# A change to a kernel

A Trainium2 kernel in Tile for eight cores. Each change is traced through the code before it is run; then its result is given, and at the end why.

## The inputs

From the reference program:

~~~python
kernel_name = 'mk_recurrent_d1_jaxref_r8_fec977'
~~~

The reference program's inputs, by name, type and shape, before any split over the cores:

~~~text
L0_attn_x: bfloat16 [1, 2048, 128]
L0_attn_Wq: bfloat16 [128, 128]
L0_attn_Wk: bfloat16 [128, 128]
L0_attn_Wv: bfloat16 [128, 128]
L0_attn_Wo: bfloat16 [128, 128]
L0_attn_gamma: bfloat16 [128]
L0_attn_beta: bfloat16 [128]
L0_ffn_ln1_w: bfloat16 [128]
L0_ffn_ln2_w: bfloat16 [128]
L0_ffn_Wq: bfloat16 [128, 128]
L0_ffn_bq: bfloat16 [128]
L0_ffn_Wk: bfloat16 [128, 32]
L0_ffn_bk: bfloat16 [32]
L0_ffn_Wv: bfloat16 [128, 32]
L0_ffn_bv: bfloat16 [32]
L0_ffn_qn_w: bfloat16 [8]
L0_ffn_kn_w: bfloat16 [8]
L0_ffn_Wg: bfloat16 [8, 8]
L0_ffn_bg: bfloat16 [8]
L0_ffn_Wo: bfloat16 [128, 128]
L0_ffn_bo: bfloat16 [128]
L0_ffn_Wr: bfloat16 [128, 8]
L0_ffn_br: bfloat16 [8]
L0_ffn_W1: bfloat16 [8, 128, 512]
L0_ffn_b1: bfloat16 [8, 512]
L0_ffn_W2: bfloat16 [8, 256, 128]
L0_ffn_b2: bfloat16 [8, 128]
~~~

## The kernel

This version passes the check below. Parts that the changes do not touch are left out, as marked.

~~~python
import numpy as np
import ml_dtypes
import concourse.bass as bass
from concourse import mybir
from contextlib import ExitStack
F32 = mybir.dt.float32
BF16 = mybir.dt.bfloat16
I32 = mybir.dt.int32
U32 = mybir.dt.uint32
ALU = mybir.AluOpType
ACTF = mybir.ActivationFunctionType
AX = mybir.AxisListType
ET = mybir.EngineType
SC = float(1.0 / np.sqrt(8.0))
BIG = 3.0e38
VORD = [0, 1, 15, 2, 14, 3, 13, 4, 12, 5, 11, 6, 10, 7, 9, 8]
VPOS = {kt: i for i, kt in enumerate(VORD)}
NA = 4
def input_shard_spec():
    return {}
def _tables():
    p = np.arange(128)
    r = p % 32
    cm = np.zeros((128, 8), np.float32)
    cm[:, 0] = r // 8 == 0
    cm[:, 1] = r // 8 == 1
    cm[:, 2] = (r == 16) | (r == 17)
    iota8 = np.broadcast_to(np.arange(8, dtype=np.float32), (128, 8))
    hm16 = (p[:, None] // 8 == np.arange(16)[None, :]).astype(np.float32)
    ident = np.eye(128, dtype=np.float32)
    cf = np.concatenate([cm, iota8, hm16, ident], 1).astype(np.float32)
    inv = 1.0 / 10000.0 ** (np.arange(0, 8, 2, dtype=np.float32) / 8)
    t = np.arange(2048, dtype=np.float32)
    fr = np.outer(t, inv.astype(np.float32)).astype(np.float32)
    cos, sin = np.cos(fr).astype(np.float32), np.sin(fr).astype(np.float32)
    cos8 = np.concatenate([cos, cos], 1)
    sin8 = np.concatenate([-sin, sin], 1)
    rep = (p[None, :] % 8 == np.arange(8)[:, None]).astype(np.float32)
    pc = np.zeros((8, 128, 80), np.float32)
    for c in range(8):
        for e in range(2):
            tt = 8 * (128 * e + p) + c
            pc[c, :, 8 * e : 8 * e + 8] = cos8[tt]
            pc[c, :, 16 + 8 * e : 24 + 8 * e] = sin8[tt]
            tt = 256 * c + 128 * e + p
            pc[c, :, 48 + 8 * e : 56 + 8 * e] = cos8[tt]
            pc[c, :, 64 + 8 * e : 72 + 8 * e] = sin8[tt]
        pc[c, :, 32:48] = p[:, None] <= 8 * np.arange(16)[None, :] + c
    return cf, ident, rep, pc
# ... lines 50 to 52 left out
    ch = []
# ... lines 54 to 65 left out
def _paired(nk, t0, q0, U):
    W = 16 * nk
# ... lines 68 to 75 left out
def seg_chunks(kind):
    if kind == "A":
        return _pack(_paired(16, 0, 0, 2))
    if kind == "F0":
        return _pack(_paired(8, 0, 0, 4))
    units = [[dict(u=(0, k), g=g, U=4, w=128, pieces=[(k, 128, 128, 0, False)]) for g in range(4)] for k in range(8)]
    return _pack(units + _paired(8, 8, 128, 4))
def kernel(tc, ins, outs):
# ... lines 84 to 91 left out
    I = lambda n: ins["L0_" + n]
    x2 = I("attn_x")[:, :, :].rearrange("o t d -> (o t) d")
    V, S, G, PE = nc.vector, nc.scalar, nc.gpsimd, nc.tensor
    with ExitStack() as st:
        cp = st.enter_context(tc.sbuf_pool(name="cp", bufs=1))
        wp = st.enter_context(tc.sbuf_pool(name="wp", bufs=2))
        pp = st.enter_context(tc.sbuf_pool(name="pp", bufs=7))
        sp = st.enter_context(tc.psum_pool(name="sp", bufs=2))
        mp = st.enter_context(tc.psum_pool(name="mp", bufs=1))
        ap_ = st.enter_context(tc.psum_pool(name="accp", bufs=1))
        st.enter_context(tc.manual_schedule(engines={ET.PE}))
        S.preload_act_table_set("natural_log_exp_and_others")
        T = lambda shape, dt, name: cp.tile(shape, dt, name=name)
        pid = nc.sync.partition_id()
        xk = T([128, 2, 128], BF16, "xk")
        xc = x2.rearrange("(c e p) d -> c p e d", c=8, p=128)
        nc.sync.dma_start(out=xk[:], in_=xc[bass.ds(pid, 1)].rearrange("o p e d -> (o p) e d"))
        xl = T([128, 2, 128], BF16, "xl")
        x8 = x2.rearrange("(e p c) d -> c p e d", c=8, p=128)
        nc.sync.dma_start(out=xl[:], in_=x8[bass.ds(pid, 1)].rearrange("o p e d -> (o p) e d"))
        pc = T([128, 80], F32, "pc")
        nc.sync.dma_start(out=pc[:], in_=pc_d[bass.ds(pid, 1)].rearrange("o p f -> (o p) f"))
        def ld(q, shape, dt, name, src):
            t = T(shape, dt, name)
            q.dma_start(out=t[:], in_=src)
            return t
        idb = ld(S, [128, 128], BF16, "idb", id_d[:, :])
        wk_ = ld(S, [128, 128], BF16, "wk_", I("attn_Wk")[:, :])
        wq_ = ld(S, [128, 128], BF16, "wq_", I("attn_Wq")[:, :])
        cf = ld(S, [128, cf_np.shape[1]], F32, "cf", cf_d[:, :])
        wf = T([128, 192], BF16, "wf")
        nc.sync.dma_start(out=wf[:, 0:128], in_=I("ffn_Wq")[:, :])
        nc.sync.dma_start(out=wf[:, 128:160], in_=I("ffn_Wk")[:, :])
        nc.sync.dma_start(out=wf[:, 160:192], in_=I("ffn_Wv")[:, :])
        wv_ = ld(nc.sync, [128, 128], BF16, "wv_", I("attn_Wv")[:, :])
        ln1 = ld(G, [128, 1], BF16, "ln1", I("ffn_ln1_w")[:].unsqueeze(1))
        bqkv = T([128, 192], BF16, "bqkv")
        G.dma_start(out=bqkv[:, 0:128], in_=I("ffn_bq")[:].partition_broadcast(128))
        G.dma_start(out=bqkv[:, 128:160], in_=I("ffn_bk")[:].partition_broadcast(128))
        G.dma_start(out=bqkv[:, 160:192], in_=I("ffn_bv")[:].partition_broadcast(128))
        qn = ld(nc.sync, [128, 8], BF16, "qn", I("ffn_qn_w")[:].partition_broadcast(128))
        kn = ld(nc.sync, [128, 8], BF16, "kn", I("ffn_kn_w")[:].partition_broadcast(128))
        bone, bm0, bm1 = cf[:, 2:3], cf[:, 0:1], cf[:, 1:2]
# ... lines 135 to 138 left out
        V.memset(eps[:, 2:3], 1e-11)
        eps5, eps6, eps11 = eps[:, 0:1], eps[:, 1:2], eps[:, 2:3]
        wkT = T([128, 2, 4, 32], BF16, "wkT")
        wqT = T([128, 2, 4, 32], BF16, "wqT")
        V.memset(wkT[:], 0.0)
        V.memset(wqT[:], 0.0)
        qtok = T([128, 2, 4, 4, 32], BF16, "qtok")
        ktok = T([128, 2, 4, 32], BF16, "ktok")
        V.memset(qtok[:], 0.0)
# ... lines 148 to 151 left out
        VA = T([128, 16, 16, 9], BF16, "VA")
        VF = T([128, 16, 4, 9], BF16, "VF")
        V.memset(VA[:, :, :, 8:9], 1.0)
        onesm = T([128, 128], BF16, "onesm")
# ... lines 156 to 158 left out
        def layernorm(x, nm):
            mv = T([128, 2, 2], F32, "mv" + nm)
            rs = T([128, 2], F32, "rs" + nm)
            o = T([128, 2, 128], BF16, "xn" + nm)
            st6 = wp.tile([128, 2, 6], F32, name="st6", tag="st6")
            for e in range(2):
                V.bn_stats(st6[:, e, :], x[:, e, :])
                V.bn_aggr(mv[:, e, :], st6[:, e, :])
            l5 = wp.tile([128, 2], F32, name="l5", tag="l5")
            l6 = wp.tile([128, 2], F32, name="l6", tag="l6")
            r1 = T([128, 2], F32, "r1" + nm)
            S.activation(l5[:], mv[:, :, 1], ACTF.Ln, bias=eps5)
            S.activation(rs[:], l5[:], ACTF.Exp, scale=-0.5)
            S.activation(l6[:], mv[:, :, 1], ACTF.Ln, bias=eps11, scale=1.0 + 1e-6)
            for e in range(2):
                V.tensor_scalar(o[:, e, :], x[:, e, :], mv[:, e, 0:1], rs[:, e : e + 1], ALU.subtract, ALU.mult)
            V.tensor_tensor(l5[:], l5[:], l6[:], ALU.subtract)
            S.activation(r1[:], l5[:], ACTF.Exp, scale=0.5)
            return mv, rs, o, r1
        mvk, rsk, xnk, r1k = layernorm(xk, "k")
        ps0 = sp.tile([128, 3, 512], F32, name="ps0", tag="s")
        ps1 = sp.tile([128, 3, 512], F32, name="ps1", tag="s")
        wps = ps0[:, 0, :].bitcast(BF16)
        PE.transpose(wps[:, 0:128], wk_[:], idb[:])
        PE.transpose(wps[:, 128:256], wq_[:], idb[:])
        S.copy(wkT[:, :, :, 0:16], wps[:, 0:128].rearrange("c (g p x) -> c p g x", g=4, p=2))
        S.copy(wqT[:, :, :, 0:16], wps[:, 128:256].rearrange("c (g p x) -> c p g x", g=4, p=2))
        xnTk = T([128, 256], BF16, "xnTk")
        xnTq = T([128, 256], BF16, "xnTq")
        K0L = T([128, 256], BF16, "K0L")
        K1L = T([128, 260], BF16, "K1L")
        QA = T([128, 2, 2, 256], BF16, "QA")
        psK, psQ = ps0[:, 1, :], ps0[:, 2, :]
        flat = lambda t, p: t[:, p].rearrange("c g x -> c (g x)")
        pt = ps1[:, 0, 0:256].bitcast(BF16)
        for e in range(2):
            PE.transpose(pt[:, 128 * e : 128 * e + 128], xnk[:, e, :], idb[:])
        V.tensor_copy(xnTk[:], pt[:, 0:256])
        PE.matmul(psK[:, 0:256], flat(wkT, 0), xnTk[:], start=True, stop=True)
        V.tensor_scalar(K0L[:], psK[:, 0:256], bone, None, ALU.add)
        mvl, rsl, xnq, r1q = layernorm(xl, "q")
        wfs = T([128, 192], BF16, "wfs")
        V.tensor_scalar(wfs[:], wf[:], ln1[:], None, ALU.mult)
        psf = ps1[:, 1, 0:384].rearrange("p (e f) -> p e f", e=2)
        for e in range(2):
            PE.matmul(psf[:, e, 128:192], xnTk[:, 128 * e : 128 * e + 128], wfs[:, 128:192], start=True, stop=True)
        for e in range(2):
            PE.transpose(pt[:, 256 + 128 * e : 384 + 128 * e], xnq[:, e, :], idb[:])
        S.copy(xnTq[:], pt[:, 256:512])
        PE.matmul(psQ[:, 0:256], flat(wqT, 0), xnTq[:], start=True, stop=True)
        S.activation(QA[:, 0, 0, :], psQ[:, 0:256], ACTF.Copy, scale=bm0)
        S.activation(QA[:, 0, 1, :], psQ[:, 0:256], ACTF.Copy, scale=bm1)
        xnG = T([128, 8, 256], BF16, "xnG")
        K0G = T([128, 8, 256], BF16, "K0G")
        K1G = T([128, 8, 260], BF16, "K1G")
        kfG = T([128, 8, 256], BF16, "kfG")
        ALLG = [list(range(8))]
        with tc.collective(replica_groups=ALLG, shared_outs=[xnG[:], K0G[:]], sems=2) as cc:
            cc.remote_dma_broadcast_einops(K0G[:], K0L[:], remote_sem=cc.sems[0], repeat="R p f -> S p R f")
            cc.remote_dma_broadcast_einops(xnG[:], xnTk[:], remote_sem=cc.sems[1], repeat="R p f -> S p R f")
            cc.wait_inc(cc.sems[0], 16, acquire=[K0G[:]])
            cc.wait_inc(cc.sems[1], 16, acquire=[xnG[:]])
        for e in range(2):
            PE.matmul(psf[:, e, 0:128], xnTq[:, 128 * e : 128 * e + 128], wfs[:, 0:128], start=True, stop=True)
        psKQ = ap_.tile([128, 512], F32, name="psKQ", tag="acc")
        PE.matmul(psKQ[:, 0:256], flat(wkT, 1), xnTk[:], start=True, stop=True)
        PE.matmul(psKQ[:, 256:512], flat(wqT, 1), xnTq[:], start=True, stop=True)
        pwv = ps1[:, 2, 0:64].bitcast(BF16)
        wvT = T([128, 128], BF16, "wvT")
        PE.transpose(pwv, wv_[:], idb[:])
        S.copy(wvT[:].rearrange("p (h d) -> p h d", d=8), pwv.rearrange("p (d h) -> p h d", h=16))
        qkv = T([128, 2, 192], F32, "qkv")
        for r1, cols in ((r1k, slice(128, 192)), (r1q, slice(0, 128))):
            for e in range(2):
                V.scalar_tensor_tensor(
                    qkv[:, e, cols], psf[:, e, cols], r1[:, e : e + 1], bqkv[:, cols], ALU.mult, ALU.add
                )
        G.memset(K1L[:, 256:260], 0.0)
        def rope(eng, lo, hi, co):
            H = (hi - lo) // 8
            n = 2 * H * 8
            t1 = wp.tile([128, 256], F32, name=f"rt1{lo}", tag=f"rt1{lo}")
            t2 = wp.tile([128, 256], F32, name=f"rt2{lo}", tag=f"rt2{lo}")
            ms = wp.tile([128, 32], F32, name=f"ms{lo}", tag=f"ms{lo}")
            sv = qkv[:, :, lo:hi].rearrange("p e (h d) -> p e h d", d=8)
            v4 = lambda t: t[:, 0:n].rearrange("p (e h d) -> p e h d", e=2, d=8)
            cb = pc[:, co : co + 16].rearrange("p (e d) -> p e d", e=2).unsqueeze(2).to_broadcast([128, 2, H, 8])
            sb = pc[:, co + 16 : co + 32].rearrange("p (e d) -> p e d", e=2).unsqueeze(2).to_broadcast([128, 2, H, 8])
            eng.tensor_tensor(v4(t1), sv, cb, ALU.mult)
            eng.tensor_tensor(v4(t2)[:, :, :, 0:4], sv[:, :, :, 4:8], sb[:, :, :, 0:4], ALU.mult)
            eng.tensor_tensor(v4(t2)[:, :, :, 4:8], sv[:, :, :, 0:4], sb[:, :, :, 4:8], ALU.mult)
            eng.tensor_tensor(t1[:, 0:n], t1[:, 0:n], t2[:, 0:n], ALU.add)
            eng.tensor_tensor(t2[:, 0:n], t1[:, 0:n], t1[:, 0:n], ALU.mult)
            V.tensor_reduce(ms[:, 0 : 2 * H], t2[:, 0:n].rearrange("p (a d) -> p a d", d=8), AX.X, ALU.add)
            S.activation(ms[:, 0 : 2 * H], ms[:, 0 : 2 * H], ACTF.Ln, bias=eps6, scale=0.125)
            S.activation(ms[:, 0 : 2 * H], ms[:, 0 : 2 * H], ACTF.Exp, scale=-0.5)
            return v4(t1), ms[:, 0 : 2 * H].rearrange("p (e h) -> p e h", e=2)
        k1, kms = rope(V, 128, 160, 48)
        V.tensor_copy(ktok[:, :, :, 8:16], qkv[:, :, 160:192].rearrange("p e (g d) -> p e g d", d=8))
        V.tensor_tensor(ktok[:, :, :, 0:8], k1, kms.unsqueeze(3).to_broadcast([128, 2, 4, 8]), ALU.mult)
        kfl = T([128, 256], BF16, "kfl")
        mask = T([128, 16], BF16, "mask")
        G.tensor_copy(mask[:], pc[:, 32:48])
        q1, qms = rope(V, 0, 128, 0)
        V.tensor_scalar(K1L[:, 0:256], psKQ[:, 0:256], bone, None, ALU.add)
        V.tensor_scalar(QA[:, 1, 0, :], psKQ[:, 256:512], bm0, None, ALU.mult)
        V.tensor_scalar(QA[:, 1, 1, :], psKQ[:, 256:512], bm1, None, ALU.mult)
        qkw = T([128, 8], F32, "qkw")
        G.tensor_tensor(qkw[:], qn[:], kn[:], ALU.mult)
        q1f = q1.rearrange("p e h d -> p (e h) d")
        V.tensor_tensor(q1f, q1f, qkw[:].unsqueeze(1).to_broadcast([128, 32, 8]), ALU.mult)
        for e in range(2):
            V.tensor_tensor(
                qtok[:, e, :, :, 0:8].rearrange("p j g d -> p g j d"),
                q1[:, e].rearrange("p (g j) d -> p g j d", g=4),
                qms[:, e].rearrange("p (g j) -> p g j", g=4).unsqueeze(3).to_broadcast([128, 4, 4, 8]),
                ALU.mult,
            )
        QF = T([128, 4, 256], BF16, "QF")
        def f_k():
            ps = mp.tile([128, 256], BF16, name="pkf", tag="m")
            for e in range(2):
                PE.transpose(ps[:, 128 * e : 128 * e + 128], ktok[:, e].rearrange("p g x -> p (g x)"), idb[:])
            V.tensor_copy(kfl[:], ps[:])
            with tc.collective(replica_groups=ALLG, shared_outs=[kfG[:], K1G[:]], sems=2) as cc:
                cc.remote_dma_broadcast_einops(kfG[:], kfl[:], remote_sem=cc.sems[0], repeat="R p f -> S p R f")
                cc.remote_dma_broadcast_einops(K1G[:], K1L[:], remote_sem=cc.sems[1], repeat="R p f -> S p R f")
                cc.wait_inc(cc.sems[0], 16, acquire=[kfG[:]])
                cc.wait_inc(cc.sems[1], 16, acquire=[K1G[:]])
        def f_q():
            ps = mp.tile([128, 4, 256], BF16, name="pqf", tag="m")
            for j in range(4):
                for e in range(2):
                    PE.transpose(ps[:, j, 128 * e : 128 * e + 128], qtok[:, e, j].rearrange("p g x -> p (g x)"), idb[:])
            V.tensor_copy(QF[:], ps[:])
        def f_v(half):
            ps = mp.tile([128, 8, 128], BF16, name="pvf", tag="m")
            for i in range(8):
                kt = 8 * half + i
                PE.transpose(ps[:, i, :], kfG[:, kt // 2, 128 * (kt % 2) : 128 * (kt % 2) + 128], idb[:])
            V.tensor_copy(
                VF[:, 8 * half : 8 * half + 8], ps[:].rearrange("p k (g x) -> p k g x", g=4)[:, :, :, 8:17]
            )
        def a_v(b):
            ps = mp.tile([128, 4, 128], F32, name="pva", tag="m")
            for i in range(4):
                kt = VORD[4 * b + i]
                PE.matmul(ps[:, i, :], xnG[:, kt // 2, 128 * (kt % 2) : 128 * (kt % 2) + 128], wvT[:], start=True, stop=True)
            V.tensor_copy(VA[:, 4 * b : 4 * b + 4, :, 0:8], ps[:].rearrange("p k (h d) -> p k h d", d=8))
# ... lines 308 to 319 left out
        b2 = ld(nc.sync, [8, 128], BF16, "b2", I("ffn_b2")[:, :])
# ... lines 321 to 323 left out
        w2 = T([128, 2, 8, 128], BF16, "w2")
        def big_loads():
            G.tensor_copy(w1[0:1, 0, 0:1], kfG[0:1, 7, 0:1])
            G.tensor_copy(w2[0:1, 0, 0, 0:1], kfG[0:1, 7, 0:1])
            nc.sync.dma_start(out=w1[:], in_=I("ffn_W1")[:, :, :].rearrange("e d f -> d e f"))
            for c in range(2):
                nc.sync.dma_start(
                    out=w2[:, c], in_=I("ffn_W2")[:, 128 * c : 128 * c + 128, :].rearrange("e p d -> p e d")
                )
        woC = T([128, 128], BF16, "woC")
        bW = T([128, 128], F32, "bW")
# ... lines 335 to 338 left out
        def prep_a():
            ps = mp.tile([128, 128], BF16, name="pwo", tag="m")
            PE.transpose(ps[:], wo_[:], idb[:])
            woS = T([128, 128], BF16, "woS")
            woT = T([128, 128], BF16, "woT")
            V.tensor_scalar(woS[:], ps[:], gam[:], None, ALU.mult)
            V.tensor_copy(woT[:], ps[:])
            betb = T([128, 128], BF16, "betb")
            G.tensor_copy(betb[:], bet[:].to_broadcast([128, 128]))
            def more():
                ps2 = mp.tile([128, 2, 128], F32, name="pwc", tag="m")
                PE.matmul(ps2[:, 0, :], onesm[:], woS[:], start=True, stop=True)
                PE.matmul(ps2[:, 1, :], betb[:], woT[:], start=True, stop=True)
                V.tensor_tensor(woC[:], woS[:], ps2[:, 0, :], ALU.subtract)
                V.tensor_copy(bW[:], ps2[:, 1, :])
            return more
        def prep_f():
            pg = mp.tile([128, 9], F32, name="pg", tag="m")
# ... lines 357 to 368 left out
        OA = T([128, 2, 128], BF16, "OA")
        OF = T([128, 2, 128], F32, "OF")
# ... lines 371 to 373 left out
        items = [(si, ch) for si, (_, _, chs) in enumerate(segs) for ch in chs]
        NI = len(items)
        seg0 = [sum(len(c) for _, _, c in segs[:i]) for i in range(len(segs) + 1)]
        Pt, pst = {}, {}
        def poff(ch, b):
            return sum(x["U"] * x["w"] for x in ch[:b])
        def scores(idx):
            si, ch = items[idx]
            br_, p, _ = segs[si]
            if br_ == "A":
                kG, Q = (K0G if p == 0 else K1G), QA[:, p]
            else:
                kG, Q = kfG, QF[:]
            pst[idx] = ps = sp.tile([128, 3, 512], F32, name="ps", tag="s")
            todo = []
            for b, bk in enumerate(ch):
                rows = slice(32 * bk["g"], 32 * bk["g"] + 32)
                U, w = bk["U"], bk["w"]
                pv = ps[:, b, 0 : U * w].rearrange("p (u c) -> p u c", u=U)
                for i, (kt, q0, n, off, _) in enumerate(bk["pieces"]):
                    todo.append((i, pv[:, :, off : off + n], rows, kt, q0, n))
            for _, o, rows, kt, q0, n in sorted(todo, key=lambda x: x[0]):
                PE.matmul(
                    o, kG[rows, kt // 2, 128 * (kt % 2) : 128 * (kt % 2) + 128], Q[rows, :, q0 : q0 + n],
                    start=True, stop=True,
                )
        def expo(idx):
            si, ch = items[idx]
            ps = pst.pop(idx)
            Pt[idx] = P = pp.tile([128, 1536], BF16, name="P", tag="P")
            tot = poff(ch, len(ch))
            if all(bk["U"] * bk["w"] == 256 for bk in ch):
                iv, ov = ps[:, 0 : len(ch), 0:256], P[:, 0:tot].rearrange("p (b c) -> p b c", c=256)
            else:
                iv, ov = ps[:].rearrange("p b c -> p (b c)")[:, 0:tot], P[:, 0:tot]
            S.activation(ov, iv, ACTF.Exp, scale=SC)
            b0 = 0
            while b0 < len(ch):
                b1_ = b0
                while b1_ < len(ch) and ch[b1_]["u"] == ch[b0]["u"]:
                    b1_ += 1
                bk = ch[b0]
                nu = (b1_ - b0) * bk["U"]
                v = P[:, poff(ch, b0) : poff(ch, b1_)].rearrange("p (u c) -> p u c", c=bk["w"])
                for _, _, _, off, diag in bk["pieces"]:
                    if diag:
                        vv = v[:, :, off : off + 16]
                        V.scalar_tensor_tensor(
                            vv, vv, BIG, mask[:].unsqueeze(1).to_broadcast([128, nu, 16]), ALU.min, ALU.mult
                        )
                b0 = b1_
# ... lines 425 to 433 left out
        def av(ui):
            _, si, blocks = units[ui]
            br_, p, _ = segs[si]
            if si not in acc_of:
                acc_of[si] = ap_.tile([128, 512], F32, name="acc", tag="acc")
# ... lines 439 to 464 left out
        def finish(si):
# ... lines 466 to 471 left out
            ot = wp.tile([128, 512], dt_, name="ot" + br_, tag="ot" + br_)
# ... lines 473 to 479 left out
            def trans():
                po = mp.tile([128, 4, 4, 32], dt_, name="po", tag="m")
# ... lines 482 to 485 left out
                rc = wp.tile([128, 4, 4], F32, name="rc", tag="rc")
# ... lines 487 to 500 left out
        g_sb = T([128, 2, 128], F32, "g_sb")
        xb = T([128, 2, 128], F32, "xb")
        def post(e):
            L = {}
            W = lambda shape, dt, name: wp.tile(shape, dt, name=name, tag=name)
            def gate_t():
                ps = mp.tile([128, 128], F32, name="pT", tag="m")
                PE.transpose(ps[:], OF[:, e, :], idf)
                L["oTb"] = oTb = W([128, 128], BF16, "oTb")
                L["oT"] = oT = W([128, 128], F32, "oT")
                V.tensor_copy(oTb[:], ps[:])
                V.tensor_copy(oT[:], ps[:])
            def gate():
                ps = mp.tile([128, 128], F32, name="pgt", tag="m")
                PE.matmul(ps[:], bd[:].rearrange("p h d -> p (h d)"), L["oTb"][:], start=True, stop=True)
                eg = W([128, 128], F32, "eg")
                S.activation(eg[:], ps[:], ACTF.Exp, bias=nbg[:], scale=-1.0)
                V.tensor_scalar(eg[:], eg[:], 1.0, None, ALU.add)
                go = W([128, 128], F32, "go")
                V.reciprocal(eg[:], eg[:])
                V.tensor_tensor(go[:], L["oT"][:], eg[:], ALU.mult)
                L["gh"] = gh = W([128, 128], BF16, "gh")
                L["gl"] = gl = W([128, 128], BF16, "gl")
                V.tensor_copy(gh[:], go[:])
                V.tensor_tensor(gl[:], go[:], gh[:], ALU.subtract)
            def wo():
                ps = mp.tile([128, 128], F32, name="pw", tag="m")
# ... lines 528 to 539 left out
            def xr_t():
                ps = mp.tile([128, 128], F32, name="pxr", tag="m")
                PE.transpose(ps[:], L["xr"][:], idf)
                L["xrT"] = xrT = W([128, 128], F32, "xrT")
                V.tensor_copy(xrT[:], ps[:])
            def router():
                ps = mp.tile([128, 8], F32, name="plg", tag="m")
# ... lines 547 to 565 left out
            def oh_t():
                ps = mp.tile([8, 128], BF16, name="poh", tag="m")
                PE.transpose(ps[:], L["oh"][:], idb[:])
                L["ohT"] = ohT = W([8, 128], BF16, "ohT")
                V.tensor_copy(ohT[:], ps[:])
            def hm(h):
                def f():
                    ps = mp.tile([128, 512], F32, name="phm", tag="m")
                    PE.matmul(
                        ps[:], L["h2b"][:], L["D"][:, 4 * h : 4 * h + 4, :].rearrange("p a b -> p (a b)"),
                        start=True, stop=True,
                    )
                    V.tensor_scalar(
                        L["hm"][:, 4 * h : 4 * h + 4, :].rearrange("p a b -> p (a b)"), ps[:], ln2[:], None, ALU.mult
                    )
                return f
            def b2s():
                ps = mp.tile([128, 128], F32, name="pb2", tag="m")
                PE.matmul(ps[:], L["ohT"][:], b2[:], start=True, stop=True)
                V.tensor_tensor(L["xr"][:], ps[:], L["xr"][:], ALU.add)
            def u(exs):
                def f():
                    if exs[0] == 0:
                        L["pu"] = mp.tile([128, 512], F32, name="pu", tag="m")
                        PE.matmul(L["pu"][:], L["ohT"][:], b1[:], start=True, stop=False)
                    ps = L["pu"]
                    for ex in exs:
                        PE.matmul(ps[:], L["hm"][:, ex, :], w1[:, ex, :], start=False, stop=ex == 7)
                    if exs[-1] == 7:
                        e2 = W([128, 256], F32, "e2")
                        S.activation(e2[:], ps[:, 256:512], ACTF.Exp, scale=-1.0)
                        V.tensor_scalar(e2[:], e2[:], 1.0, None, ALU.add)
                        L["act"] = act = W([128, 256], BF16, "actt")
                        V.reciprocal(e2[:], e2[:])
                        V.tensor_tensor(act[:], ps[:, 0:256], e2[:], ALU.mult)
                return f
            def act_t():
                ps = mp.tile([128, 256], BF16, name="pat", tag="m")
                for c in range(2):
                    PE.transpose(ps[:, 128 * c : 128 * c + 128], L["act"][:, 128 * c : 128 * c + 128], idb[:])
                L["aT"] = aT = W([128, 256], BF16, "aT")
                V.tensor_copy(aT[:], ps[:])
            def y(h):
                def f():
                    ps = mp.tile([128, 4, 128], F32, name="py", tag="m")
                    for c in range(2):
                        PE.matmul(
                            ps[:].rearrange("p a b -> p (a b)"), L["aT"][:, 128 * c : 128 * c + 128],
                            w2[:, c, 4 * h : 4 * h + 4, :].rearrange("p a b -> p (a b)"), start=c == 0, stop=c == 1,
                        )
                    xr = L["xr"]
                    for i in range(4):
                        ex = 4 * h + i
                        V.scalar_tensor_tensor(
                            xr[:], ps[:, i, :], L["ohf"][:, ex : ex + 1], xr[:], ALU.mult, ALU.add
                        )
                    if h == 1:
                        z, g = xr[:], g_sb[:, e, :]
                        S.activation(g, z, ACTF.Exp, scale=-1.0)
                        V.tensor_scalar(g, g, 1.0, None, ALU.add)
                        V.reciprocal(g, g)
                        V.tensor_tensor(g, z, g, ALU.mult)
                        G.tensor_tensor(xb[:, e, :], g, bW[:], ALU.mult)
                        G.tensor_tensor(xb[:, e, :], xb[:, e, :], xl[:, e, :], ALU.add)
                return f
            return [
                (1, gate_t), (2, gate), (4, wo), (5, xr_t), (6, router), (8, oh_t), (8, hm(0)), (9, hm(1)), (10, b2s),
                (10, u([0])), (11, u([1, 2])), (12, u([3, 4])), (13, u([5, 6])), (14, u([7])), (17, act_t),
                (18, y(0)), (19, y(1)),
            ]
        br_of = lambda si: segs[si][0]
        fill = {}
        add = lambda c, *fs: fill.setdefault(c, []).extend(fs)
        add(-1, f_k, lambda: a_v(0), f_q)
        add(0, lambda: a_v(1))
        add(NA - 1, lambda: f_v(0), big_loads)
        add(NA, lambda: f_v(1))
        more = []
        add(NA + 1, lambda: more.append(prep_a()))
        add(NA + 2, lambda: more[0]())
        add(NA + 3, prep_f)
        add(NA + 4, lambda: a_v(2))
        add(NA + 5, lambda: a_v(3))
        ui = 0
        scores(0)
        scores(1)
        expo(0)
        for f in fill[-1]:
            f()
        for c in range(NI + 1):
            if c + 1 < NI:
                expo(c + 1)
            if c + 2 < NI:
                scores(c + 2)
            for f in fill.get(c, []):
                f()
            lag = 2 if c < NI - 1 else 1
            while ui < len(units) and units[ui][0] <= c - lag:
                av(ui)
                si = units[ui][1]
                ui += 1
                if ui < len(units) and units[ui][1] != si:
                    for f in finish(si):
                        add(c + 1, f)
                    if br_of(si) == "F":
                        for d, f in post(segs[si][1]):
                            add(c + 1 + d, f)
        for c in sorted(fill):
            if c > NI:
                for f in fill[c]:
                    f()
        for f in finish(len(segs) - 1):
            f()
        st6a = wp.tile([128, 2, 6], F32, name="st6a", tag="st6")
# ... lines 680 to 683 left out
        OT = T([128, 2, 128], BF16, "OT")
        tg = T([128, 2, 128], F32, "tg")
        pO = sp.tile([128, 3, 512], F32, name="pO", tag="s")
        pt = pO[:, 0, 0:128].bitcast(BF16).rearrange("p (e t) -> p e t", e=2)
# ... lines 688 to 701 left out
        with tc.collective(replica_groups=ALLG, shared_outs=[every[0][:], every[1][:]], sems=2) as cc:
# ... lines 703 to 706 left out
            for e in range(2):
                cc.wait_inc(cc.sems[e], 16, acquire=[every[e][:]])
        for e in range(2):
            (nc.sync if e == 0 else nc.scalar).dma_start(out=ov[e], in_=every[e][:])
~~~

## The check

Each version is built for the chip and then run in the instruction-level simulator with its race detector on. The run must end, and the outputs must be finite and agree with the reference within bounds. A version can fail by a data race, a semaphore race, a deadlock, NaN or inf, wrong values, a read of memory that it has not written, or a refusal by the build. The simulator fills memory that was never written with NaN and refuses most reads of bytes that still belong to an earlier tile. Tile gives a tile its slot at its first write; tiles of one tag take their slots in the order in which the code first writes them, while other ready work may be reordered; a deadlock over slots is found when the kernel is built.

## Change 1, to the kernel above

~~~diff
--- before.py
+++ after.py
@@ -15,7 +15,7 @@
 BIG = 3.0e38
 VORD = [0, 1, 15, 2, 14, 3, 13, 4, 12, 5, 11, 6, 10, 7, 9, 8]
 VPOS = {kt: i for i, kt in enumerate(VORD)}
-NA = 4
+NA = 5
 def input_shard_spec():
     return {}
 def _tables():
@@ -99,8 +99,7 @@
         sp = st.enter_context(tc.psum_pool(name="sp", bufs=2))
         mp = st.enter_context(tc.psum_pool(name="mp", bufs=1))
         ap_ = st.enter_context(tc.psum_pool(name="accp", bufs=1))
-        st.enter_context(tc.manual_schedule(engines={ET.PE}))
-        S.preload_act_table_set("natural_log_exp_and_others")
+        st.enter_context(tc.manual_schedule(engines={ET.PE, ET.Activation, ET.DVE}))
         T = lambda shape, dt, name: cp.tile(shape, dt, name=name)
         pid = nc.sync.partition_id()
         xk = T([128, 2, 128], BF16, "xk")
@@ -119,6 +118,7 @@
         wk_ = ld(S, [128, 128], BF16, "wk_", I("attn_Wk")[:, :])
         wq_ = ld(S, [128, 128], BF16, "wq_", I("attn_Wq")[:, :])
         cf = ld(S, [128, cf_np.shape[1]], F32, "cf", cf_d[:, :])
+        S.preload_act_table_set("natural_log_exp_and_others")
         wf = T([128, 192], BF16, "wf")
         nc.sync.dma_start(out=wf[:, 0:128], in_=I("ffn_Wq")[:, :])
         nc.sync.dma_start(out=wf[:, 128:160], in_=I("ffn_Wk")[:, :])
@@ -142,9 +142,7 @@
         wqT = T([128, 2, 4, 32], BF16, "wqT")
         V.memset(wkT[:], 0.0)
         V.memset(wqT[:], 0.0)
-        qtok = T([128, 2, 4, 4, 32], BF16, "qtok")
         ktok = T([128, 2, 4, 32], BF16, "ktok")
-        V.memset(qtok[:], 0.0)
         V.memset(ktok[:], 0.0)
         V.memset(ktok[:, :, :, 16:18], 1.0)
         zb = T([128, 512], BF16, "zb")
@@ -152,139 +150,170 @@
         VA = T([128, 16, 16, 9], BF16, "VA")
         VF = T([128, 16, 4, 9], BF16, "VF")
         V.memset(VA[:, :, :, 8:9], 1.0)
+        qtok = T([128, 2, 4, 4, 32], BF16, "qtok")
+        V.memset(qtok[:], 0.0)
         onesm = T([128, 128], BF16, "onesm")
         V.memset(onesm[:], 1.0 / 128)
         ones1 = T([1, 128], BF16, "ones1")
         V.memset(ones1[:], 1.0)
-        def layernorm(x, nm):
-            mv = T([128, 2, 2], F32, "mv" + nm)
-            rs = T([128, 2], F32, "rs" + nm)
-            o = T([128, 2, 128], BF16, "xn" + nm)
-            st6 = wp.tile([128, 2, 6], F32, name="st6", tag="st6")
-            for e in range(2):
-                V.bn_stats(st6[:, e, :], x[:, e, :])
-                V.bn_aggr(mv[:, e, :], st6[:, e, :])
-            l5 = wp.tile([128, 2], F32, name="l5", tag="l5")
-            l6 = wp.tile([128, 2], F32, name="l6", tag="l6")
-            r1 = T([128, 2], F32, "r1" + nm)
-            S.activation(l5[:], mv[:, :, 1], ACTF.Ln, bias=eps5)
-            S.activation(rs[:], l5[:], ACTF.Exp, scale=-0.5)
-            S.activation(l6[:], mv[:, :, 1], ACTF.Ln, bias=eps11, scale=1.0 + 1e-6)
-            for e in range(2):
-                V.tensor_scalar(o[:, e, :], x[:, e, :], mv[:, e, 0:1], rs[:, e : e + 1], ALU.subtract, ALU.mult)
-            V.tensor_tensor(l5[:], l5[:], l6[:], ALU.subtract)
-            S.activation(r1[:], l5[:], ACTF.Exp, scale=0.5)
-            return mv, rs, o, r1
-        mvk, rsk, xnk, r1k = layernorm(xk, "k")
+        class LN:
+            def __init__(self, x, nm):
+                self.x = x
+                self.mv = T([128, 2, 2], F32, "mv" + nm)
+                self.rs = T([128, 2], F32, "rs" + nm)
+                self.r1 = T([128, 2], F32, "r1" + nm)
+                self.o = T([128, 2, 128], BF16, "xn" + nm)
+                self.st6 = T([128, 2, 6], F32, "st6" + nm)
+                self.l5 = T([128, 2], F32, "l5" + nm)
+                self.l6 = T([128, 2], F32, "l6" + nm)
+            def stats(self):
+                for e in range(2):
+                    V.bn_stats(self.st6[:, e, :], self.x[:, e, :])
+                for e in range(2):
+                    V.bn_aggr(self.mv[:, e, :], self.st6[:, e, :])
+            def rstd(self):
+                S.activation(self.l5[:], self.mv[:, :, 1], ACTF.Ln, bias=eps5)
+                S.activation(self.l6[:], self.mv[:, :, 1], ACTF.Ln, bias=eps11, scale=1.0 + 1e-6)
+                S.activation(self.rs[:], self.l5[:], ACTF.Exp, scale=-0.5)
+            def norm(self):
+                for e in range(2):
+                    V.tensor_scalar(
+                        self.o[:, e, :], self.x[:, e, :], self.mv[:, e, 0:1], self.rs[:, e : e + 1],
+                        ALU.subtract, ALU.mult,
+                    )
+                V.tensor_tensor(self.l5[:], self.l5[:], self.l6[:], ALU.subtract)
+            def rms(self):
+                S.activation(self.r1[:], self.l5[:], ACTF.Exp, scale=0.5)
+        lk, lq = LN(xk, "k"), LN(xl, "q")
+        mvl, rsl = lq.mv, lq.rs
         ps0 = sp.tile([128, 3, 512], F32, name="ps0", tag="s")
         ps1 = sp.tile([128, 3, 512], F32, name="ps1", tag="s")
+        psF = mp.tile([128, 2, 192], F32, name="psF", tag="m")
+        psKQ = ap_.tile([128, 512], F32, name="psKQ", tag="acc")
+        psK, psQ = ps0[:, 1, 0:256], ps0[:, 2, 0:256]
         wps = ps0[:, 0, :].bitcast(BF16)
-        PE.transpose(wps[:, 0:128], wk_[:], idb[:])
-        PE.transpose(wps[:, 128:256], wq_[:], idb[:])
-        S.copy(wkT[:, :, :, 0:16], wps[:, 0:128].rearrange("c (g p x) -> c p g x", g=4, p=2))
-        S.copy(wqT[:, :, :, 0:16], wps[:, 128:256].rearrange("c (g p x) -> c p g x", g=4, p=2))
+        pt = ps1[:, 0, 0:256].bitcast(BF16)
+        pwv = ps1[:, 2, 0:64].bitcast(BF16)
         xnTk = T([128, 256], BF16, "xnTk")
         xnTq = T([128, 256], BF16, "xnTq")
         K0L = T([128, 256], BF16, "K0L")
         K1L = T([128, 260], BF16, "K1L")
         QA = T([128, 2, 2, 256], BF16, "QA")
-        psK, psQ = ps0[:, 1, :], ps0[:, 2, :]
-        flat = lambda t, p: t[:, p].rearrange("c g x -> c (g x)")
-        pt = ps1[:, 0, 0:256].bitcast(BF16)
-        for e in range(2):
-            PE.transpose(pt[:, 128 * e : 128 * e + 128], xnk[:, e, :], idb[:])
-        V.tensor_copy(xnTk[:], pt[:, 0:256])
-        PE.matmul(psK[:, 0:256], flat(wkT, 0), xnTk[:], start=True, stop=True)
-        V.tensor_scalar(K0L[:], psK[:, 0:256], bone, None, ALU.add)
-        mvl, rsl, xnq, r1q = layernorm(xl, "q")
         wfs = T([128, 192], BF16, "wfs")
-        V.tensor_scalar(wfs[:], wf[:], ln1[:], None, ALU.mult)
-        psf = ps1[:, 1, 0:384].rearrange("p (e f) -> p e f", e=2)
-        for e in range(2):
-            PE.matmul(psf[:, e, 128:192], xnTk[:, 128 * e : 128 * e + 128], wfs[:, 128:192], start=True, stop=True)
-        for e in range(2):
-            PE.transpose(pt[:, 256 + 128 * e : 384 + 128 * e], xnq[:, e, :], idb[:])
-        S.copy(xnTq[:], pt[:, 256:512])
-        PE.matmul(psQ[:, 0:256], flat(wqT, 0), xnTq[:], start=True, stop=True)
-        S.activation(QA[:, 0, 0, :], psQ[:, 0:256], ACTF.Copy, scale=bm0)
-        S.activation(QA[:, 0, 1, :], psQ[:, 0:256], ACTF.Copy, scale=bm1)
+        wvT = T([128, 128], BF16, "wvT")
+        qkv = T([128, 2, 192], F32, "qkv")
+        kfl = T([128, 256], BF16, "kfl")
+        mask = T([128, 16], BF16, "mask")
+        qkw = T([128, 8], F32, "qkw")
+        QF = T([128, 4, 256], BF16, "QF")
         xnG = T([128, 8, 256], BF16, "xnG")
         K0G = T([128, 8, 256], BF16, "K0G")
         K1G = T([128, 8, 260], BF16, "K1G")
         kfG = T([128, 8, 256], BF16, "kfG")
         ALLG = [list(range(8))]
-        with tc.collective(replica_groups=ALLG, shared_outs=[xnG[:], K0G[:]], sems=2) as cc:
-            cc.remote_dma_broadcast_einops(K0G[:], K0L[:], remote_sem=cc.sems[0], repeat="R p f -> S p R f")
-            cc.remote_dma_broadcast_einops(xnG[:], xnTk[:], remote_sem=cc.sems[1], repeat="R p f -> S p R f")
-            cc.wait_inc(cc.sems[0], 16, acquire=[K0G[:]])
-            cc.wait_inc(cc.sems[1], 16, acquire=[xnG[:]])
+        flat = lambda t, p: t[:, p].rearrange("c g x -> c (g x)")
+        G.memset(K1L[:, 256:260], 0.0)
+        PE.transpose(wps[:, 0:128], wk_[:], idb[:])
+        PE.transpose(wps[:, 128:256], wq_[:], idb[:])
+        S.copy(wkT[:, :, :, 0:16], wps[:, 0:128].rearrange("c (g p x) -> c p g x", g=4, p=2))
+        S.copy(wqT[:, :, :, 0:16], wps[:, 128:256].rearrange("c (g p x) -> c p g x", g=4, p=2))
+        lk.stats()
+        lk.rstd()
+        lq.stats()
+        lq.rstd()
+        lk.norm()
+        lk.rms()
         for e in range(2):
-            PE.matmul(psf[:, e, 0:128], xnTq[:, 128 * e : 128 * e + 128], wfs[:, 0:128], start=True, stop=True)
-        psKQ = ap_.tile([128, 512], F32, name="psKQ", tag="acc")
+            PE.transpose(pt[:, 128 * e : 128 * e + 128], lk.o[:, e, :], idb[:])
+        V.tensor_copy(xnTk[:], pt[:, 0:256])
+        PE.matmul(psK, flat(wkT, 0), xnTk[:], start=True, stop=True)
+        lq.norm()
+        lq.rms()
+        V.tensor_scalar(K0L[:], psK, bone, None, ALU.add)
+        for e in range(2):
+            PE.transpose(pt[:, 256 + 128 * e : 384 + 128 * e], lq.o[:, e, :], idb[:])
+        S.copy(xnTq[:], pt[:, 256:512])
+        V.tensor_scalar(wfs[:], wf[:], ln1[:], None, ALU.mult)
+        for e in range(2):
+            PE.matmul(psF[:, e, 128:192], xnTk[:, 128 * e : 128 * e + 128], wfs[:, 128:192], start=True, stop=True)
+        PE.matmul(psQ, flat(wqT, 0), xnTq[:], start=True, stop=True)
+        S.activation(QA[:, 0, 0, :], psQ, ACTF.Copy, scale=bm0)
+        S.activation(QA[:, 0, 1, :], psQ, ACTF.Copy, scale=bm1)
+        exch = ExitStack()
+        cc = exch.enter_context(
+            tc.collective(replica_groups=ALLG, shared_outs=[xnG[:], K0G[:], kfG[:], K1G[:]], sems=4)
+        )
+        def gather(i, dst, src):
+            cc.remote_dma_broadcast_einops(dst[:], src[:], remote_sem=cc.sems[i], repeat="R p f -> S p R f")
+            cc.wait_inc(cc.sems[i], 16, acquire=[dst[:]])
+        gather(0, K0G, K0L)
+        gather(1, xnG, xnTk)
+        for e in range(2):
+            PE.matmul(psF[:, e, 0:128], xnTq[:, 128 * e : 128 * e + 128], wfs[:, 0:128], start=True, stop=True)
+        PE.transpose(pwv, wv_[:], idb[:])
+        S.copy(wvT[:].rearrange("p (h d) -> p h d", d=8), pwv.rearrange("p (d h) -> p h d", h=16))
         PE.matmul(psKQ[:, 0:256], flat(wkT, 1), xnTk[:], start=True, stop=True)
         PE.matmul(psKQ[:, 256:512], flat(wqT, 1), xnTq[:], start=True, stop=True)
-        pwv = ps1[:, 2, 0:64].bitcast(BF16)
-        wvT = T([128, 128], BF16, "wvT")
-        PE.transpose(pwv, wv_[:], idb[:])
-        S.copy(wvT[:].rearrange("p (h d) -> p h d", d=8), pwv.rearrange("p (d h) -> p h d", h=16))
-        qkv = T([128, 2, 192], F32, "qkv")
-        for r1, cols in ((r1k, slice(128, 192)), (r1q, slice(0, 128))):
+        def proj(r1, cols):
             for e in range(2):
                 V.scalar_tensor_tensor(
-                    qkv[:, e, cols], psf[:, e, cols], r1[:, e : e + 1], bqkv[:, cols], ALU.mult, ALU.add
+                    qkv[:, e, cols], psF[:, e, cols], r1[:, e : e + 1], bqkv[:, cols], ALU.mult, ALU.add
                 )
-        G.memset(K1L[:, 256:260], 0.0)
-        def rope(eng, lo, hi, co):
-            H = (hi - lo) // 8
-            n = 2 * H * 8
-            t1 = wp.tile([128, 256], F32, name=f"rt1{lo}", tag=f"rt1{lo}")
-            t2 = wp.tile([128, 256], F32, name=f"rt2{lo}", tag=f"rt2{lo}")
-            ms = wp.tile([128, 32], F32, name=f"ms{lo}", tag=f"ms{lo}")
-            sv = qkv[:, :, lo:hi].rearrange("p e (h d) -> p e h d", d=8)
-            v4 = lambda t: t[:, 0:n].rearrange("p (e h d) -> p e h d", e=2, d=8)
-            cb = pc[:, co : co + 16].rearrange("p (e d) -> p e d", e=2).unsqueeze(2).to_broadcast([128, 2, H, 8])
-            sb = pc[:, co + 16 : co + 32].rearrange("p (e d) -> p e d", e=2).unsqueeze(2).to_broadcast([128, 2, H, 8])
-            eng.tensor_tensor(v4(t1), sv, cb, ALU.mult)
-            eng.tensor_tensor(v4(t2)[:, :, :, 0:4], sv[:, :, :, 4:8], sb[:, :, :, 0:4], ALU.mult)
-            eng.tensor_tensor(v4(t2)[:, :, :, 4:8], sv[:, :, :, 0:4], sb[:, :, :, 4:8], ALU.mult)
-            eng.tensor_tensor(t1[:, 0:n], t1[:, 0:n], t2[:, 0:n], ALU.add)
-            eng.tensor_tensor(t2[:, 0:n], t1[:, 0:n], t1[:, 0:n], ALU.mult)
-            V.tensor_reduce(ms[:, 0 : 2 * H], t2[:, 0:n].rearrange("p (a d) -> p a d", d=8), AX.X, ALU.add)
-            S.activation(ms[:, 0 : 2 * H], ms[:, 0 : 2 * H], ACTF.Ln, bias=eps6, scale=0.125)
-            S.activation(ms[:, 0 : 2 * H], ms[:, 0 : 2 * H], ACTF.Exp, scale=-0.5)
-            return v4(t1), ms[:, 0 : 2 * H].rearrange("p (e h) -> p e h", e=2)
-        k1, kms = rope(V, 128, 160, 48)
+        class Rope:
+            def __init__(self, lo, hi, co):
+                H = (hi - lo) // 8
+                self.n = n = 2 * H * 8
+                self.t1 = T([128, n], F32, f"rt1{lo}")
+                self.t2 = T([128, n], F32, f"rt2{lo}")
+                self.ms = T([128, 2 * H], F32, f"ms{lo}")
+                self.sv = qkv[:, :, lo:hi].rearrange("p e (h d) -> p e h d", d=8)
+                self.v4 = lambda t: t[:].rearrange("p (e h d) -> p e h d", e=2, d=8)
+                bc = lambda a: a.rearrange("p (e d) -> p e d", e=2).unsqueeze(2).to_broadcast([128, 2, H, 8])
+                self.cb, self.sb = bc(pc[:, co : co + 16]), bc(pc[:, co + 16 : co + 32])
+            def rot(self):
+                t1, t2, sv, sb = self.v4(self.t1), self.v4(self.t2), self.sv, self.sb
+                V.tensor_tensor(t1, sv, self.cb, ALU.mult)
+                V.tensor_tensor(t2[:, :, :, 0:4], sv[:, :, :, 4:8], sb[:, :, :, 0:4], ALU.mult)
+                V.tensor_tensor(t2[:, :, :, 4:8], sv[:, :, :, 0:4], sb[:, :, :, 4:8], ALU.mult)
+                V.tensor_tensor(self.t1[:], self.t1[:], self.t2[:], ALU.add)
+                V.tensor_tensor(self.t2[:], self.t1[:], self.t1[:], ALU.mult)
+                V.tensor_reduce(self.ms[:], self.t2[:].rearrange("p (a d) -> p a d", d=8), AX.X, ALU.add)
+            def rms(self):
+                S.activation(self.ms[:], self.ms[:], ACTF.Ln, bias=eps6, scale=0.125)
+                S.activation(self.ms[:], self.ms[:], ACTF.Exp, scale=-0.5)
+                return self.v4(self.t1), self.ms[:].rearrange("p (e h) -> p e h", e=2)
+        proj(lk.r1, slice(128, 192))
+        rk, rq = Rope(128, 160, 48), Rope(0, 128, 0)
+        rk.rot()
+        k1, kms = rk.rms()
         V.tensor_copy(ktok[:, :, :, 8:16], qkv[:, :, 160:192].rearrange("p e (g d) -> p e g d", d=8))
+        proj(lq.r1, slice(0, 128))
         V.tensor_tensor(ktok[:, :, :, 0:8], k1, kms.unsqueeze(3).to_broadcast([128, 2, 4, 8]), ALU.mult)
-        kfl = T([128, 256], BF16, "kfl")
-        mask = T([128, 16], BF16, "mask")
         G.tensor_copy(mask[:], pc[:, 32:48])
-        q1, qms = rope(V, 0, 128, 0)
-        V.tensor_scalar(K1L[:, 0:256], psKQ[:, 0:256], bone, None, ALU.add)
-        V.tensor_scalar(QA[:, 1, 0, :], psKQ[:, 256:512], bm0, None, ALU.mult)
-        V.tensor_scalar(QA[:, 1, 1, :], psKQ[:, 256:512], bm1, None, ALU.mult)
-        qkw = T([128, 8], F32, "qkw")
         G.tensor_tensor(qkw[:], qn[:], kn[:], ALU.mult)
-        q1f = q1.rearrange("p e h d -> p (e h) d")
-        V.tensor_tensor(q1f, q1f, qkw[:].unsqueeze(1).to_broadcast([128, 32, 8]), ALU.mult)
-        for e in range(2):
-            V.tensor_tensor(
-                qtok[:, e, :, :, 0:8].rearrange("p j g d -> p g j d"),
-                q1[:, e].rearrange("p (g j) d -> p g j d", g=4),
-                qms[:, e].rearrange("p (g j) -> p g j", g=4).unsqueeze(3).to_broadcast([128, 4, 4, 8]),
-                ALU.mult,
-            )
-        QF = T([128, 4, 256], BF16, "QF")
+        def kq1():
+            V.tensor_scalar(K1L[:, 0:256], psKQ[:, 0:256], bone, None, ALU.add)
+            gather(3, K1G, K1L)
+            exch.close()
+            V.tensor_scalar(QA[:, 1, 0, :], psKQ[:, 256:512], bm0, None, ALU.mult)
+            V.tensor_scalar(QA[:, 1, 1, :], psKQ[:, 256:512], bm1, None, ALU.mult)
+        def q_tok():
+            q1, qms = rq.rms()
+            q1f = q1.rearrange("p e h d -> p (e h) d")
+            V.tensor_tensor(q1f, q1f, qkw[:].unsqueeze(1).to_broadcast([128, 32, 8]), ALU.mult)
+            for e in range(2):
+                V.tensor_tensor(
+                    qtok[:, e, :, :, 0:8].rearrange("p j g d -> p g j d"),
+                    q1[:, e].rearrange("p (g j) d -> p g j d", g=4),
+                    qms[:, e].rearrange("p (g j) -> p g j", g=4).unsqueeze(3).to_broadcast([128, 4, 4, 8]),
+                    ALU.mult,
+                )
         def f_k():
             ps = mp.tile([128, 256], BF16, name="pkf", tag="m")
             for e in range(2):
                 PE.transpose(ps[:, 128 * e : 128 * e + 128], ktok[:, e].rearrange("p g x -> p (g x)"), idb[:])
             V.tensor_copy(kfl[:], ps[:])
-            with tc.collective(replica_groups=ALLG, shared_outs=[kfG[:], K1G[:]], sems=2) as cc:
-                cc.remote_dma_broadcast_einops(kfG[:], kfl[:], remote_sem=cc.sems[0], repeat="R p f -> S p R f")
-                cc.remote_dma_broadcast_einops(K1G[:], K1L[:], remote_sem=cc.sems[1], repeat="R p f -> S p R f")
-                cc.wait_inc(cc.sems[0], 16, acquire=[kfG[:]])
-                cc.wait_inc(cc.sems[1], 16, acquire=[K1G[:]])
+            gather(2, kfG, kfl)
         def f_q():
             ps = mp.tile([128, 4, 256], BF16, name="pqf", tag="m")
             for j in range(4):
@@ -407,6 +436,9 @@
             else:
                 iv, ov = ps[:].rearrange("p b c -> p (b c)")[:, 0:tot], P[:, 0:tot]
             S.activation(ov, iv, ACTF.Exp, scale=SC)
+        def masks(idx):
+            ch = items[idx][1]
+            P = Pt[idx]
             b0 = 0
             while b0 < len(ch):
                 b1_ = b0
@@ -513,11 +545,13 @@
             def gate():
                 ps = mp.tile([128, 128], F32, name="pgt", tag="m")
                 PE.matmul(ps[:], bd[:].rearrange("p h d -> p (h d)"), L["oTb"][:], start=True, stop=True)
-                eg = W([128, 128], F32, "eg")
+                L["eg"] = eg = W([128, 128], F32, "eg")
                 S.activation(eg[:], ps[:], ACTF.Exp, bias=nbg[:], scale=-1.0)
+            def gate2():
+                eg = L["eg"]
                 V.tensor_scalar(eg[:], eg[:], 1.0, None, ALU.add)
+                V.reciprocal(eg[:], eg[:])
                 go = W([128, 128], F32, "go")
-                V.reciprocal(eg[:], eg[:])
                 V.tensor_tensor(go[:], L["oT"][:], eg[:], ALU.mult)
                 L["gh"] = gh = W([128, 128], BF16, "gh")
                 L["gl"] = gl = W([128, 128], BF16, "gl")
@@ -579,10 +613,6 @@
                         L["hm"][:, 4 * h : 4 * h + 4, :].rearrange("p a b -> p (a b)"), ps[:], ln2[:], None, ALU.mult
                     )
                 return f
-            def b2s():
-                ps = mp.tile([128, 128], F32, name="pb2", tag="m")
-                PE.matmul(ps[:], L["ohT"][:], b2[:], start=True, stop=True)
-                V.tensor_tensor(L["xr"][:], ps[:], L["xr"][:], ALU.add)
             def u(exs):
                 def f():
                     if exs[0] == 0:
@@ -594,17 +624,23 @@
                     if exs[-1] == 7:
                         e2 = W([128, 256], F32, "e2")
                         S.activation(e2[:], ps[:, 256:512], ACTF.Exp, scale=-1.0)
-                        V.tensor_scalar(e2[:], e2[:], 1.0, None, ALU.add)
-                        L["act"] = act = W([128, 256], BF16, "actt")
-                        V.reciprocal(e2[:], e2[:])
-                        V.tensor_tensor(act[:], ps[:, 0:256], e2[:], ALU.mult)
+                        L["e2"] = e2
                 return f
+            def act2():
+                e2 = L["e2"]
+                V.tensor_scalar(e2[:], e2[:], 1.0, None, ALU.add)
+                L["act"] = act = W([128, 256], BF16, "actt")
+                V.reciprocal(e2[:], e2[:])
+                V.tensor_tensor(act[:], L["pu"][:, 0:256], e2[:], ALU.mult)
             def act_t():
-                ps = mp.tile([128, 256], BF16, name="pat", tag="m")
+                pb = mp.tile([128, 512], F32, name="pat", tag="m")
+                ps = pb[:, 0:128].bitcast(BF16)
                 for c in range(2):
                     PE.transpose(ps[:, 128 * c : 128 * c + 128], L["act"][:, 128 * c : 128 * c + 128], idb[:])
+                PE.matmul(pb[:, 128:256], L["ohT"][:], b2[:], start=True, stop=True)
                 L["aT"] = aT = W([128, 256], BF16, "aT")
-                V.tensor_copy(aT[:], ps[:])
+                V.tensor_copy(aT[:], ps)
+                V.tensor_tensor(L["xr"][:], pb[:, 128:256], L["xr"][:], ALU.add)
             def y(h):
                 def f():
                     ps = mp.tile([128, 4, 128], F32, name="py", tag="m")
@@ -622,24 +658,26 @@
                     if h == 1:
                         z, g = xr[:], g_sb[:, e, :]
                         S.activation(g, z, ACTF.Exp, scale=-1.0)
-                        V.tensor_scalar(g, g, 1.0, None, ALU.add)
-                        V.reciprocal(g, g)
-                        V.tensor_tensor(g, z, g, ALU.mult)
-                        G.tensor_tensor(xb[:, e, :], g, bW[:], ALU.mult)
-                        G.tensor_tensor(xb[:, e, :], xb[:, e, :], xl[:, e, :], ALU.add)
                 return f
+            def silu():
+                z, g = L["xr"][:], g_sb[:, e, :]
+                V.tensor_scalar(g, g, 1.0, None, ALU.add)
+                V.reciprocal(g, g)
+                V.tensor_tensor(g, z, g, ALU.mult)
+                G.tensor_tensor(xb[:, e, :], g, bW[:], ALU.mult)
+                G.tensor_tensor(xb[:, e, :], xb[:, e, :], xl[:, e, :], ALU.add)
             return [
-                (1, gate_t), (2, gate), (4, wo), (5, xr_t), (6, router), (8, oh_t), (8, hm(0)), (9, hm(1)), (10, b2s),
-                (10, u([0])), (11, u([1, 2])), (12, u([3, 4])), (13, u([5, 6])), (14, u([7])), (17, act_t),
-                (18, y(0)), (19, y(1)),
+                (1, gate_t), (2, gate), (3, gate2), (4, wo), (5, xr_t), (6, router), (7, oh_t), (8, hm(0)), (9, hm(1)),
+                (10, u([0, 1])), (11, u([2, 3])), (12, u([4, 5])), (13, u([6, 7])), (14, act2), (16, act_t),
+                (17, y(0)), (18, y(1)), (19, silu),
             ]
         br_of = lambda si: segs[si][0]
         fill = {}
         add = lambda c, *fs: fill.setdefault(c, []).extend(fs)
-        add(-1, f_k, lambda: a_v(0), f_q)
-        add(0, lambda: a_v(1))
-        add(NA - 1, lambda: f_v(0), big_loads)
-        add(NA, lambda: f_v(1))
+        add(0, q_tok, kq1, f_q)
+        add(1, lambda: a_v(1))
+        add(NA - 2, lambda: f_v(0))
+        add(NA - 1, lambda: f_v(1), big_loads)
         more = []
         add(NA + 1, lambda: more.append(prep_a()))
         add(NA + 2, lambda: more[0]())
@@ -649,17 +687,18 @@
         ui = 0
         scores(0)
         scores(1)
+        f_k()
+        rq.rot()
         expo(0)
-        for f in fill[-1]:
-            f()
+        a_v(0)
         for c in range(NI + 1):
+            if c < NI:
+                masks(c)
             if c + 1 < NI:
                 expo(c + 1)
             if c + 2 < NI:
                 scores(c + 2)
-            for f in fill.get(c, []):
-                f()
-            lag = 2 if c < NI - 1 else 1
+            lag = 1
             while ui < len(units) and units[ui][0] <= c - lag:
                 av(ui)
                 si = units[ui][1]
@@ -670,6 +709,8 @@
                     if br_of(si) == "F":
                         for d, f in post(segs[si][1]):
                             add(c + 1 + d, f)
+            for f in fill.get(c, []):
+                f()
         for c in sorted(fill):
             if c > NI:
                 for f in fill[c]:
~~~

### Trace

1. Hunks in order:
 - `NA` 4→5, which moves fills (and any use in left-out lines).
 - ACT and DVE become manually scheduled, with the table preload after four ACT DMAs.
 - The `qtok` memset moves.
 - `LN` and `Rope` classes take `cp` tiles.
 - `psF` takes tag "m", and `psKQ` takes "acc" earlier.
 - One collective with four sems and `gather(i)` replaces two collectives.
 - `masks` splits from `expo`; `gate2`, `act2` and `silu` split off.
 - `b2s` merges into `act_t`, in columns 128:256 of `pat`.
 - Fills run after `av`, the lag is always 1, and fills move.

2. Layer norm order. DVE: `lk.stats`, `lq.stats`, `lk.norm`, copy to `xnTk`, `lq.norm`, `K0L`, `wfs`. ACT: two weight copies, `lk.rstd`, `lq.rstd`, `lk.rms`, `lq.rms`, copy to `xnTq`. Can fixed orders form a cycle? `lk.norm` needs `rs` from `lk.rstd`, which needs only `lk.stats`. `lq.rstd` needs `lq.stats`, issued before `lk.norm`. `lk.rms` needs the subtraction ending `lk.norm`. All point backwards. `l5` is overwritten by the subtraction after `S.activation(self.rs[:], self.l5[:], ...)` has read it, as a tracked WAR. Values equal the old ones.

3. PE prologue: two weight transposes, `lk.o` transposes, `psK`, `lq.o` transposes, `psF` k columns, `psQ`, `psF` q columns, `pwv`, `psKQ`. `psK` needs `wkT` (ACT copies, first on ACT after the loads) and `xnTk`. The `psF` k columns need `wfs`, which follows `K0L` on DVE, and `K0L` needs `psK`, earlier on PE. No cycle.

4. PSUM legality. `psF` is 2*192*4 = 1536 bytes, one bank. Each matmul there is single with `start=True`. The Trainium skill's PSUM page says the first flag clears bits over the bank, not data, so finished neighbours survive. `psKQ` likewise. Pools need 2*3+1+1 = 8 banks, as before.

5. Slots of the prologue tiles. Can `pkf` wait for ever on `psF` (tag "m", one slot)? The last `psF` readers are `proj(lq.r1, slice(0, 128))` on DVE, before `f_k`'s copy, and they need PE work already issued. Closed. Can `acc` wait on `psKQ`? Its readers are in `kq1`, at fill 0. The first `av` needs `units[ui][0] <= c - 1`, so c=1 at the earliest, after fill 0. That closes it; moving fills after `av` would matter only had `av` run at c=0. `ps0` and `ps1` are last read by the `QA` and `wvT` ACT operations, before `expo(0)`.

6. `Rope`. `rq.t1` has 2*16*8 = 256 columns and `ms` 32; for k they are 64 and 8. The `pc` slices are 0:16 with 16:32, and 48:64 with 64:80, within 80. The sum of squares is taken in `rot`, before `q_tok` multiplies by `qkw`, as in the old order. `qtok` is zeroed before `q_tok` fills columns 0:8, so padding is written.

7. Collective. The gather order is 0 (`K0L`), 1 (`xnTk`), 2 (`kfl`, in `f_k`), 3 (`K1L`, in `kq1`), each with its own sem and one 16 increment, as in the old waits. Can cores block each other through an early wait? Each core sends i before waiting on i. `kfl` needs `ktok`, hence no Pool work behind wait 1. `K1L` comes after `q_tok`, which needs `qkw` from Pool. `qkw` is coded before gather 2, and even if Pool reached it after wait 2, peers' `kfl` copies precede `q_tok` on DVE. `K1L[:, 256:260]` is memset before all gathers. No cycle. All four destinations are fresh `cp` tiles with no earlier access, so a single opening for them exposes no older reader. `exch.close()` follows wait 3. Ordinary instructions now sit inside the open collective; the printed lines show nothing making that illegal.

8. First trips. Before the loop: `scores(0)`, `scores(1)`, `f_k`, `rq.rot`, `expo(0)`, `a_v(0)`. c=0: `masks(0)`, `expo(1)`, `scores(2)` (slot of 0, read by `expo(0)`), `q_tok`, `kq1`, `f_q`. c=1: `masks(1)`, `expo(2)`, `scores(3)`, `a_v(1)`. Is `P` masked before `av`? `masks(c-1)` ran one trip earlier. Is `Pt[c]` present? `expo(c)` ran at c-1. Last trips: `masks` guarded by `c < NI`; at c=NI the lag admits chunk NI-1, already masked.

9. `VA` coverage. `a_v(0)` gives VORD positions 0 to 3, `a_v(1)` 4 to 7. If blocks pack three to a chunk, position 4 first occurs in chunk 2, used by `av` at c=3 at the earliest, after `a_v(1)` at c=1. Positions up to 6 suffice for five chunks. The `segs` line is left out; fills `f_v` at NA-2 and NA-1 suggest F begins at chunk NA, with the rest of A later. Then `av` of chunk 5 runs at c=6 at the earliest, after `f_v` at 3 and 4, and F scores at c=3 follow `f_q` at 0. Five chunks would cut a four-group unit; how `av` and `finish` treat this is unseen.

10. Is `pu` held across other "m" tiles? It is first written at offset 10 and last read by `act2` at offset 14. Between lie only `u` calls; `hm(1)` is at 9 and `act_t` at 16. Could a `trans` of another segment fall inside? Under the inferred packing, A keeps 7 chunks after F, giving offset 7; with NA=4 it was 8. F0 to F1 is 18 chunks, offset 18. The old window was also 10 to 14, with `pu` read at 14. No printed line enters it.

11. `act_t`. BF16 transposes fill bytes 0:512 of `pat`, and the matmul writes 512:1024 of the same bank, with `start=True` clearing only bits. DVE reads come after. `xr` receives the b2 term at 16, before `y(0)` at 17, so the sum is the same up to order. Each DVE instruction has one PSUM input. `oh_t` at 7 needs `L["oh"]`, set in `router` at 6 and before the old use at 8; its writer is in left-out lines.

12. Splits. `gate2` at 3 precedes `wo` at 4; `L["eg"]` and `L["e2"]` are stored before use. `silu` at 19 may pass NI and is run by the closing `sorted(fill)` loop before the tail. `b2` is loaded with no reader lost, and the dropped names `xnk`, `xnq`, `psf` appear in no printed later line; `mvl` and `rsl` are kept.

13. Weighing. No fault is met. The riskiest new accesses are `acc` after `psKQ`, closed by `kq1` in fill 0 ahead of the first `av`, at c=1 at the earliest, and `pu` across five fills, closed by offsets 10 to 14 containing no other "m" tile. Remaining doubt lies in the open collective and the unseen split at NA=5. Forecast: it passes.

Verdict before the run: it passes the check (chance of passing: 77 in 100).

### Result

The version passed the check.

## Why change 1 passed

A near version read memory that it had not written, or went out of bounds:

~~~text
concourse.bass_interp.WorkerFailure: Worker process crashed during simulation: 2 (exit code 1), 5 (exit code 1)
Worker 2 raised RuntimeError: Attempt to read data for sbuf tensor K1L_190 (id: 46) accessed memory that's partially uninitialized
(The other workers' errors are in this exception's `raised`, and on stderr.)
~~~

From that version to this one:

~~~diff
--- before.py
+++ after.py
@@ -240,9 +240,13 @@
         S.activation(QA[:, 0, 0, :], psQ, ACTF.Copy, scale=bm0)
         S.activation(QA[:, 0, 1, :], psQ, ACTF.Copy, scale=bm1)
-        with tc.collective(replica_groups=ALLG, shared_outs=[xnG[:], K0G[:]], sems=2) as cc:
-            cc.remote_dma_broadcast_einops(K0G[:], K0L[:], remote_sem=cc.sems[0], repeat="R p f -> S p R f")
-            cc.remote_dma_broadcast_einops(xnG[:], xnTk[:], remote_sem=cc.sems[1], repeat="R p f -> S p R f")
-            cc.wait_inc(cc.sems[0], 16, acquire=[K0G[:]])
-            cc.wait_inc(cc.sems[1], 16, acquire=[xnG[:]])
+        exch = ExitStack()
+        cc = exch.enter_context(
+            tc.collective(replica_groups=ALLG, shared_outs=[xnG[:], K0G[:], kfG[:], K1G[:]], sems=4)
+        )
+        def gather(i, dst, src):
+            cc.remote_dma_broadcast_einops(dst[:], src[:], remote_sem=cc.sems[i], repeat="R p f -> S p R f")
+            cc.wait_inc(cc.sems[i], 16, acquire=[dst[:]])
+        gather(0, K0G, K0L)
+        gather(1, xnG, xnTk)
         for e in range(2):
             PE.matmul(psF[:, e, 0:128], xnTq[:, 128 * e : 128 * e + 128], wfs[:, 0:128], start=True, stop=True)
@@ -290,4 +294,6 @@
         def kq1():
             V.tensor_scalar(K1L[:, 0:256], psKQ[:, 0:256], bone, None, ALU.add)
+            gather(3, K1G, K1L)
+            exch.close()
             V.tensor_scalar(QA[:, 1, 0, :], psKQ[:, 256:512], bm0, None, ALU.mult)
             V.tensor_scalar(QA[:, 1, 1, :], psKQ[:, 256:512], bm1, None, ALU.mult)
@@ -308,9 +314,5 @@
                 PE.transpose(ps[:, 128 * e : 128 * e + 128], ktok[:, e].rearrange("p g x -> p (g x)"), idb[:])
             V.tensor_copy(kfl[:], ps[:])
-            with tc.collective(replica_groups=ALLG, shared_outs=[kfG[:], K1G[:]], sems=2) as cc:
-                cc.remote_dma_broadcast_einops(kfG[:], kfl[:], remote_sem=cc.sems[0], repeat="R p f -> S p R f")
-                cc.remote_dma_broadcast_einops(K1G[:], K1L[:], remote_sem=cc.sems[1], repeat="R p f -> S p R f")
-                cc.wait_inc(cc.sems[0], 16, acquire=[kfG[:]])
-                cc.wait_inc(cc.sems[1], 16, acquire=[K1G[:]])
+            gather(2, kfG, kfl)
         def f_q():
             ps = mp.tile([128, 4, 256], BF16, name="pqf", tag="m")
~~~

The easiest break was the source of the last exchange. `K1L` gets its last four columns from `G.memset(K1L[:, 256:260], 0.0)`, but columns 0:256 only from `V.tensor_scalar(K1L[:, 0:256], psKQ[:, 0:256], bone, None, ALU.add)`, which the change moves into `kq1`. That function runs in fill 0, after `f_k()`.

In the near version `f_k` still held the send of `K1L`, so the send was coded before the write of columns 0:256. Tile draws dependencies from accesses already traced; a writer coded later cannot hold an earlier reader. With the memset bytes alone written, the simulator's "K1L_190 ... partially uninitialized" follows.

Here `gather(3, K1G, K1L)` stands directly after that write, so the send reads all 260 columns. In the kernel before the change, the write of `K1L[:, 0:256]` was in the prologue, ahead of `f_k`.

`exch` stays open so the third and fourth sends can be made at different places, each with its own semaphore. `exch.close()` comes after the fourth. The first reader of `K1G`, a `scores` call for an A segment whose `p` is not 0, waits for the count through `acquire=[dst[:]]`; `scores(0)` to `scores(2)` precede the fourth gather in code, and the pass shows they do not read `K1G`.

On a chip. No chip run of this version is shown, and a pass in the simulator leaves that open.

The trace in hindsight. Step 7 decided it, but thinly: it gave the gather order and the memset, and never said that the write of `K1L[:, 0:256]` must precede the send. Its doubt about early waits was framed on waits blocking Pool ("even if Pool reached it after wait 2"). False: `cc.wait_inc` holds no engine by default; it orders this core's accesses to the acquired buffers.

Step 7 also says `K1L` "comes after `q_tok`, which needs `qkw`", true in order.

Step 9's five chunks, step 10's "A keeps 7 chunks after F" and "18 chunks", and step 11's `oh` rested on left-out lines or a guess. The pass settles the doubts about the open collective and the split at `NA = 5`, in the simulator.

To carry over. When a change moves the producer of a remote send's source into a later function, check that the send is coded after the last write of every byte it reads, not only after a partial memset.
